# A change to a kernel

A Trainium2 kernel in Tile for eight cores. Each change is traced through the code before it is run; then its result is given, and at the end why.

## The inputs

From the reference program:

~~~python
kernel_name = 'mk_seq_postln_d1_jaxref_r8_f42381'
~~~

The reference program's inputs, by name, type and shape, before any split over the cores:

~~~text
L0_attn_hidden_states: bfloat16 [4, 512, 512]
L0_attn_wq: bfloat16 [512, 512]
L0_attn_bq: bfloat16 [512]
L0_attn_wk: bfloat16 [512, 512]
L0_attn_bk: bfloat16 [512]
L0_attn_wv: bfloat16 [512, 512]
L0_attn_bv: bfloat16 [512]
L0_attn_wl: bfloat16 [512, 512]
L0_attn_bl: bfloat16 [512]
L0_ffn_w1: bfloat16 [1376, 512]
L0_ffn_w2: bfloat16 [1376, 512]
L0_ffn_w3: bfloat16 [512, 1376]
~~~

## The kernel

This version passes the check below.

~~~python
import numpy as np
from concourse import mybir
from concourse.masks import make_identity
bf = mybir.dt.bfloat16
f32 = mybir.dt.float32
i16 = mybir.dt.int16
A = mybir.AluOpType
F = mybir.ActivationFunctionType
X = mybir.AxisListType.X
NF4 = np.array([-1.0, -0.6961928009986877, -0.5250730514526367, -0.39491748809814453,
                -0.28444138169288635, -0.18477343022823334, -0.09105003625154495, 0.0,
                0.07958029955625534, 0.16093020141124725, 0.24611230194568634,
                0.33791524171829224, 0.44070982933044434, 0.5626170039176941,
                0.7229568362236023, 1.0], dtype=np.float32)
BOUNDS = (NF4[:-1] + NF4[1:]) * np.float32(0.5)
KEY = 32767.0
GROUPS = [list(range(8))]
def _bf16(v):
    u = np.array(v, np.float32).view(np.uint32)
    u = (u + 0x7FFF + ((u >> 16) & 1)) & 0xFFFF0000
    return float(u.astype(np.uint32).view(np.float32))
def _steps():
    out = [None] * 15
    at = 0.0
    for k in range(7, 15):
        d = _bf16(float(NF4[k + 1]) - at)
        at += d
        out[k] = (float(BOUNDS[k]) * KEY, A.is_gt, d)
    at = 0.0
    for k in range(6, -1, -1):
        d = _bf16(float(NF4[k]) - at)
        at += d
        out[k] = (float(BOUNDS[k]) * KEY, A.is_le, d)
    return out
def input_shard_spec():
    a = ("core_a", "core_b", "hbm")
    return {
        "L0_attn_hidden_states": (("core_a", "core_b"), "hbm", None),
        "L0_ffn_w1": (None, a),
        "L0_ffn_w2": (None, a),
        "L0_ffn_w3": (a, None),
    }
def kernel(tc, ins, outs):
    nc = tc.nc
    V, S, P, T = nc.vector, nc.scalar, nc.gpsimd, nc.tensor
    x = ins["L0_attn_hidden_states"].rearrange("a s c -> (a s) c")
    w1, w2, w3 = ins["L0_ffn_w1"], ins["L0_ffn_w2"], ins["L0_ffn_w3"]
    out = outs[0].rearrange("a s c -> (a s) c")
    with tc.sbuf_pool(name="cst", bufs=1) as cst, tc.sbuf_pool(name="wk", bufs=2) as wk, \
            tc.sbuf_pool(name="stp", bufs=4) as stp, \
            tc.psum_pool(name="pd", bufs=3) as pd, tc.psum_pool(name="pq", bufs=1) as pq, \
            tc.psum_pool(name="ps", bufs=1) as ps:
        wa = cst.tile([128, 11, 2, 64], bf, name="wa")
        wb = cst.tile([128, 768], bf, name="wb")
        P.memset(wa[96:128, 10], 0.0)
        P.memset(wb[32:64, 640:768], 0.0)
        P.memset(wb[96:128, 640:768], 0.0)
        for i, w in enumerate((w1, w2)):
            nc.sync.dma_start(out=wa[:, 0:10, i, :], in_=w[0:1280, :].rearrange("(t p) c -> p t c", p=128))
            nc.scalar.dma_start(out=wa[0:96, 10, i, :], in_=w[1280:1376, :])
        w3f = w3.rearrange("d h -> (d h)").rearrange("(r f) -> r f", f=2752)
        nc.scalar.dma_start(out=wb[0:32, :], in_=w3f[:, 0:768])
        nc.scalar.dma_start(out=wb[32:64, 0:640], in_=w3f[:, 768:1408])
        nc.scalar.dma_start(out=wb[64:96, :], in_=w3f[:, 1344:2112])
        nc.scalar.dma_start(out=wb[96:128, 0:640], in_=w3f[:, 2112:2752])
        xT = cst.tile([128, 4, 256], bf, name="xT")
        nc.sync.dma_start_transpose(xT[:], x)
        xTp = cst.tile([128, 4, 2, 4, 32], bf, name="xTp")
        for n in range(4):
            P.tensor_copy(xTp[:, n], xT[:, n, :].rearrange("p (t j c) -> p t c j", t=2, c=4))
        wqkvT = []
        for n in ("q", "k", "v"):
            t = cst.tile([128, 4, 512], bf, name=f"w{n}T")
            nc.sync.dma_start_transpose(t[:], ins[f"L0_attn_w{n}"][:, :])
            wqkvT.append(t)
        xtok = cst.tile([128, 2, 512], bf, name="xtok")
        nc.sync.dma_start(out=xtok[:], in_=x.rearrange("(t p) c -> p t c", p=128))
        bias = cst.tile([128, 3, 512], bf, name="bias")
        P.memset(bias[:], 0.0)
        for i, n in enumerate(("q", "k", "v")):
            nc.sync.dma_start(out=bias[0:1, i, :], in_=ins[f"L0_attn_b{n}"].rearrange("(a n) -> a n", a=1))
        ident = cst.tile([128, 128], bf, name="ident")
        make_identity(nc, ident[:])
        one0 = cst.tile([128, 128], bf, name="one0")
        P.memset(one0[:], 0.0)
        P.memset(one0[0:1, :], 1.0)
        epsn = cst.tile([128, 2], f32, name="epsn")
        P.memset(epsn[:, 0:1], 1e-5)
        P.memset(epsn[:, 1:2], -0.5)
        qk = []
        for t in range(2):
            pair = []
            for n in range(2):
                z = cst.tile([128, 16, 32, 2], bf, name=f"qk{t}{n}")
                P.memset(z[:], 0.0)
                pair.append(z)
            qk.append(pair)
        v2 = []
        for t in range(2):
            z = cst.tile([128, 32, 18], bf, name=f"v2{t}")
            P.memset(z[:], 1.0)
            v2.append(z)
        steps = _steps()
        def keys(w, nblk, name):
            am = cst.tile([128, nblk], f32, name=f"am{name}")
            V.tensor_reduce(am[:], w, axis=X, op=A.max, apply_absolute_value=True)
            rc = cst.tile([128, nblk], f32, name=f"rc{name}")
            V.tensor_scalar(rc[:], am[:], 1.2e-38, None, op0=A.max)
            V.reciprocal(rc[:], rc[:])
            key = cst.tile([128, nblk, 64], i16, name=f"key{name}")
            V.scalar_tensor_tensor(key[:], w, KEY, rc[:].unsqueeze(2).broadcast_to([128, nblk, 64]),
                                   op0=A.mult, op1=A.mult)
            return am, key
        def dequant(w, nblk, name, banks):
            am, key = keys(w, nblk, name)
            kf = key[:].rearrange("p b c -> p (b c)")
            acc = [pd.tile([128, 512], f32, name=f"acc{name}{i}", tag="pd") for i in range(len(banks))]
            for n, (th, op, d) in enumerate(steps):
                s = stp.tile([128, nblk * 64], bf, name="step" + name)
                V.tensor_scalar(s[:], kf, th, d, op0=op, op1=A.mult)
                for i, (lo, hi) in enumerate(banks):
                    T.matmul(acc[i][:, 0:(hi - lo)], lhsT=ident[:], rhs=s[:, lo:hi], start=(n == 0), stop=(n == 14))
            dq = cst.tile([128, nblk, 64], bf, name=f"dq{name}")
            for i, (lo, hi) in enumerate(banks):
                b0, b1 = lo // 64, hi // 64
                V.tensor_tensor(out=dq[:, b0:b1, :], in0=acc[i][:, 0:(hi - lo)].rearrange("p (b c) -> p b c", c=64),
                                in1=am[:, b0:b1].unsqueeze(2).broadcast_to([128, b1 - b0, 64]), op=A.mult)
            return dq
        W12 = cst.tile([128, 8, 1376], bf, name="W12")
        W3T = cst.tile([128, 8, 11, 64], bf, name="W3T")
        dqa = dequant(wa[:].rearrange("p t w c -> p (t w) c"), 22, "a", [(0, 512), (512, 1024), (1024, 1408)])
        m12 = cst.tile([128, 1376], bf, name="m12")
        for c0, c1 in ((0, 4), (4, 8), (8, 11)):
            pt = pd.tile([128, 512], bf, name="pta", tag="pd")
            h0, h1 = 128 * c0, min(128 * c1, 1376)
            for t in range(c0, c1):
                k = 128 if t < 10 else 96
                T.transpose(pt[:, (t - c0) * 128:(t - c0) * 128 + k],
                            dqa[0:k, 2 * t:2 * t + 2, :].rearrange("p w c -> p (w c)"), ident[0:k, 0:k])
            S.copy(m12[:, h0:h1], pt[:, 0:h1 - h0])
        with tc.collective(replica_groups=GROUPS, shared_outs=[W12[:]], sems=1) as cc:
            inc = cc.remote_dma_broadcast_einops(W12[:], m12[:], remote_sem=cc.sems[0], repeat="R p f -> S p R f")
            cc.wait_inc(cc.sems[0], inc, acquire=[W12[:]])
        dqb = dequant(wb[:].rearrange("p (b c) -> p b c", c=64), 12, "b", [(0, 512), (512, 768)])
        db = dqb[:].rearrange("p b c -> p (b c)")
        m3 = cst.tile([128, 11, 64], bf, name="m3")
        P.memset(m3[96:128, 10, :], 0.0)
        m3v = m3[:].rearrange("p t (r b) -> p t b r", b=2)
        for b in range(2):
            pt = pd.tile([128, 512], bf, name="ptb", tag="pd")
            for xx in range(6):
                lo = xx * 128 + 32 * b
                m = min(128, 768 - lo)
                T.transpose(pt[0:m, xx * 64:(xx + 1) * 64], db[64 * b:64 * b + 64, lo:lo + m],
                            ident[64 * b:64 * b + 64, 64 * b:64 * b + 64])
            if b == 1:
                T.transpose(pt[96:128, 384:448], db[64:128, 0:32], ident[64:128, 64:128])
            pv = pt[:, 0:384].rearrange("p (x a r) -> p x a r", a=2, r=32)
            if b == 0:
                S.copy(m3v[:, 0:6, 0, :], pv[:, :, 0, :])
            else:
                S.copy(m3v[:, 0:5, 1, :], pv[:, 0:5, 0, :])
                S.copy(m3v[0:96, 5, 1, :], pv[0:96, 5, 0, :])
                S.copy(m3v[96:128, 5, 1, :], pt[96:128, 416:448])
            S.copy(m3v[:, 6:10, b, :], pv[:, 0:4, 1, :])
            S.copy(m3v[0:96, 10, b, :], pv[0:96, 4, 1, :])
        with tc.collective(replica_groups=GROUPS, shared_outs=[W3T[:]], sems=1) as cc:
            inc = cc.remote_dma_broadcast_einops(W3T[:].rearrange("p r t d -> p r (t d)"),
                                                 m3[:].rearrange("p t d -> p (t d)"),
                                                 remote_sem=cc.sems[0], repeat="R p f -> S p R f")
            cc.wait_inc(cc.sems[0], inc, acquire=[W3T[:]])
        x1s = []
        x1T = cst.tile([128, 8, 256], bf, name="x1T")
        def layernorm(r, o):
            st = wk.tile([128, 6], f32, name="st")
            V.bn_stats(st[:], r)
            mv = wk.tile([128, 2], f32, name="mv")
            V.bn_aggr(mv[:], st[:])
            rs = wk.tile([128, 1], f32, name="rs")
            P.tensor_tensor(out=rs[:], in0=mv[:, 1:2], in1=epsn[:, 0:1], op=A.add)
            P.tensor_tensor(out=rs[:], in0=rs[:], in1=epsn[:, 1:2], op=A.pow)
            V.tensor_scalar(o, r, mv[:, 0:1], rs[:], op0=A.subtract, op1=A.mult)
        for t in range(2):
            tok = slice(128 * t, 128 * t + 128)
            nat = xT[:, :, tok]
            prm = xTp[:, :, t].rearrange("p n c j -> p n (c j)")
            sc = []
            for n in range(3):
                pp = pq.tile([128, 512], f32, name="pqkv", tag="pq")
                for c in range(4):
                    T.matmul(pp[:], lhsT=nat[:, c] if n < 2 else prm[:, c], rhs=wqkvT[n][:, c, :],
                             start=(c == 0), stop=False)
                T.matmul(pp[:], lhsT=one0[:], rhs=bias[:, n, :], start=False, stop=True)
                if n < 2:
                    S.copy(qk[t][n][:, :, 0:16, :].rearrange("p a d b -> p a b d"),
                           pp[:].rearrange("p (a b d) -> p a b d", a=16, b=2))
                    z = wk.tile([128, 32, 32], bf, name=f"qkT{n}")
                    V.transpose(z[:].rearrange("p j h -> p (j h)").bitcast(f32).rearrange("p (j a) -> p a j", a=16),
                                qk[t][n][:].rearrange("p a d b -> p (a d b)").bitcast(f32).rearrange("p (a d) -> p a d", a=16))
                    sc.append(z)
                else:
                    vt = wk.tile([128, 512], bf, name="vt")
                    S.copy(vt[:], pp[:])
                    V.transpose(v2[t][:].rearrange("p j d -> p (j d)").bitcast(f32).rearrange("p (j d) -> p d j", d=9)[:, 0:8, :],
                                vt[:].bitcast(f32).rearrange("p (t d) -> p d t", d=8))
            qT, kT = sc
            big = ps.tile([128, 4, 512], f32, name="big", tag="ps")
            for m in range(8):
                for c in range(4):
                    for g in range(4):
                        gs = slice(32 * g, 32 * g + 32)
                        T.matmul(big[32 * c:32 * c + 32, g, 32 * m:32 * m + 32], lhsT=qT[gs, 4 * m + c, :],
                                 rhs=kT[gs, 4 * m + c, :], start=True, stop=True)
            sv = big[:, :, 0:256].rearrange("p g (m t) -> p g m t", t=32)
            mx = wk.tile([128, 4, 8], f32, name="mx")
            V.tensor_reduce(mx[:], sv, axis=X, op=A.max)
            df = wk.tile([128, 32, 32], f32, name="df")
            V.tensor_tensor(out=df[:].rearrange("p (g m) t -> p g m t", g=4), in0=sv,
                            in1=mx[:].unsqueeze(3).broadcast_to([128, 4, 8, 32]), op=A.subtract)
            pr = wk.tile([128, 16, 32, 2], bf, name="pr")
            S.activation(pr[:].rearrange("p a t b -> p a b t"), df[:].rearrange("p (a b) t -> p a b t", b=2),
                         F.Exp, scale=0.25)
            pT = wk.tile([128, 16, 32, 2], bf, name="pT")
            V.transpose(pT[:].rearrange("p a t b -> p (a t b)").bitcast(f32),
                        pr[:].rearrange("p a t b -> p (a t b)").bitcast(f32))
            for g in range(4):
                for m in range(8):
                    for c in range(4):
                        cs = slice(32 * c, 32 * c + 32)
                        j = 8 * g + m
                        T.matmul(big[32 * g:32 * g + 32, c, 256 + 17 * m:256 + 17 * m + 17], lhsT=pT[cs, j // 2, :, j % 2],
                                 rhs=v2[t][cs, j, 0:17], start=True, stop=True)
            cv = big[:, :, 256:392].rearrange("p c (m d) -> p c m d", d=17)
            rc = wk.tile([128, 4, 8], f32, name="rcs")
            V.reciprocal(rc[:], cv[:, :, :, 16])
            cn = wk.tile([128, 8, 4, 16], bf, name="cn")
            V.tensor_tensor(out=cn[:].rearrange("p m c d -> p c m d"), in0=cv[:, :, :, 0:16],
                            in1=rc[:].unsqueeze(3).broadcast_to([128, 4, 8, 16]), op=A.mult)
            ct = wk.tile([128, 512], bf, name="ct")
            V.transpose(ct[:].bitcast(f32).rearrange("p (h d) -> p d h", d=8),
                        cn[:].rearrange("p m c d -> p (m c d)").bitcast(f32).rearrange("p (j d) -> p d j", d=8))
            r = wk.tile([128, 512], f32, name="res")
            V.tensor_tensor(out=r[:], in0=ct[:], in1=xtok[:, t, :], op=A.add)
            x1 = cst.tile([128, 512], bf, name=f"x1{t}")
            layernorm(r[:], x1[:])
            x1s.append(x1)
            pt = pd.tile([128, 8, 128], bf, name="ptx", tag="pd")
            xd = wk.tile([128, 8, 2, 64], bf, name="xd")
            S.copy(xd[:], x1[:].rearrange("p (r c) -> p r c", c=64).unsqueeze(2).broadcast_to([128, 8, 2, 64]))
            for q in range(8):
                T.transpose(pt[:, q, :], xd[:, q].rearrange("p a c -> p (a c)"), ident[:])
            V.tensor_copy(x1T[:, :, tok], pt[:])
        po = [pd.tile([128, 512], f32, name=f"po{t}", tag="pd") for t in range(2)]
        for pi in range(6):
            tiles = [h for h in (2 * pi, 2 * pi + 1) if h < 11]
            gu = ps.tile([128, 4, 512], f32, name="gu", tag="ps")
            pg = gu[:, 2 * (pi % 2)]
            pu = gu[:, 2 * (pi % 2) + 1]
            n = len(tiles)
            mm = 128 if n == 2 else 96
            for i, h in enumerate(tiles):
                m = 128 if h < 10 else 96
                for q in range(8):
                    T.matmul(pg[0:m, 256 * i:256 * i + 256], lhsT=W12[0:64, q, 128 * h:128 * h + m], rhs=x1T[0:64, q, :],
                             start=(q == 0), stop=(q == 7))
                    T.matmul(pu[0:m, 256 * i:256 * i + 256], lhsT=W12[64:128, q, 128 * h:128 * h + m], rhs=x1T[64:128, q, :],
                             start=(q == 0), stop=(q == 7))
            sg = wk.tile([128, 512], bf, name="sg")
            S.activation(sg[0:mm, 0:256 * n], pg[0:mm, 0:256 * n], F.Silu)
            hT = wk.tile([128, 512], bf, name="hT")
            V.tensor_tensor(out=hT[0:mm, 0:256 * n], in0=sg[0:mm, 0:256 * n], in1=pu[0:mm, 0:256 * n], op=A.mult)
            for i, h in enumerate(tiles):
                m = 128 if h < 10 else 96
                for t in range(2):
                    T.matmul(po[t][:], lhsT=hT[0:m, 256 * i + 128 * t:256 * i + 128 * t + 128], rhs=W3T[0:m, :, h, :],
                             start=(h == 0), stop=(h == 10))
        every = cst.tile([128, 8, 2, 512], bf, name="every")
        ov = out.rearrange("(r t p) c -> p r t c", p=128, t=2)
        with tc.collective(replica_groups=GROUPS, shared_outs=[every[:]], sems=2) as cc:
            for t in range(2):
                r = wk.tile([128, 512], f32, name="res")
                V.tensor_tensor(out=r[:], in0=po[t][:], in1=x1s[t][:], op=A.add)
                y = wk.tile([128, 512], bf, name="y")
                layernorm(r[:], y[:])
                inc = cc.remote_dma_broadcast_einops(every[:, :, t, :], y[:], remote_sem=cc.sems[t], repeat="R p f -> S p R f")
            for t in range(2):
                cc.wait_inc(cc.sems[t], inc, acquire=[every[:, :, t, :]])
        for t in range(2):
            nc.sync.dma_start(out=ov[:, :, t, :], in_=every[:, :, t, :])
~~~

## The check

Each version is built for the chip and then run in the instruction-level simulator with its race detector on. The run must end, and the outputs must be finite and agree with the reference within bounds. A version can fail by a data race, a semaphore race, a deadlock, NaN or inf, wrong values, a read of memory that it has not written, or a refusal by the build. The simulator fills memory that was never written with NaN and refuses most reads of bytes that still belong to an earlier tile. Tile gives a tile its slot at its first write; tiles of one tag take their slots in the order in which the code first writes them, while other ready work may be reordered; a deadlock over slots is found when the kernel is built.

## Change 1, to the kernel above

~~~diff
--- before.py
+++ after.py
@@ -15,6 +15,8 @@
 BOUNDS = (NF4[:-1] + NF4[1:]) * np.float32(0.5)
 KEY = 32767.0
 GROUPS = [list(range(8))]
+ACT_A = (2, 5, 9, 12)
+ACT_B = (1, 4, 7, 9, 11, 13)
 def _bf16(v):
     u = np.array(v, np.float32).view(np.uint32)
     u = (u + 0x7FFF + ((u >> 16) & 1)) & 0xFFFF0000
@@ -42,248 +44,424 @@
     }
 def kernel(tc, ins, outs):
     nc = tc.nc
+    E = mybir.EngineType
+    with tc.sbuf_pool(name="cst", bufs=1) as cst, tc.sbuf_pool(name="wk", bufs=2) as wk, \
+            tc.sbuf_pool(name="stp", bufs=6) as stp, tc.psum_pool(name="pp", bufs=1) as pp, \
+            tc.manual_schedule(engines={E.PE, E.Activation, E.DVE, E.Pool, E.SP}):
+        _body(tc, ins, outs, cst, wk, stp, pp)
+def _body(tc, ins, outs, cst, wk, stp, pp):
+    nc = tc.nc
     V, S, P, T = nc.vector, nc.scalar, nc.gpsimd, nc.tensor
     x = ins["L0_attn_hidden_states"].rearrange("a s c -> (a s) c")
     w1, w2, w3 = ins["L0_ffn_w1"], ins["L0_ffn_w2"], ins["L0_ffn_w3"]
     out = outs[0].rearrange("a s c -> (a s) c")
-    with tc.sbuf_pool(name="cst", bufs=1) as cst, tc.sbuf_pool(name="wk", bufs=2) as wk, \
-            tc.sbuf_pool(name="stp", bufs=4) as stp, \
-            tc.psum_pool(name="pd", bufs=3) as pd, tc.psum_pool(name="pq", bufs=1) as pq, \
-            tc.psum_pool(name="ps", bufs=1) as ps:
-        wa = cst.tile([128, 11, 2, 64], bf, name="wa")
-        wb = cst.tile([128, 768], bf, name="wb")
-        P.memset(wa[96:128, 10], 0.0)
-        P.memset(wb[32:64, 640:768], 0.0)
-        P.memset(wb[96:128, 640:768], 0.0)
-        for i, w in enumerate((w1, w2)):
-            nc.sync.dma_start(out=wa[:, 0:10, i, :], in_=w[0:1280, :].rearrange("(t p) c -> p t c", p=128))
-            nc.scalar.dma_start(out=wa[0:96, 10, i, :], in_=w[1280:1376, :])
-        w3f = w3.rearrange("d h -> (d h)").rearrange("(r f) -> r f", f=2752)
-        nc.scalar.dma_start(out=wb[0:32, :], in_=w3f[:, 0:768])
-        nc.scalar.dma_start(out=wb[32:64, 0:640], in_=w3f[:, 768:1408])
-        nc.scalar.dma_start(out=wb[64:96, :], in_=w3f[:, 1344:2112])
-        nc.scalar.dma_start(out=wb[96:128, 0:640], in_=w3f[:, 2112:2752])
-        xT = cst.tile([128, 4, 256], bf, name="xT")
-        nc.sync.dma_start_transpose(xT[:], x)
-        xTp = cst.tile([128, 4, 2, 4, 32], bf, name="xTp")
-        for n in range(4):
-            P.tensor_copy(xTp[:, n], xT[:, n, :].rearrange("p (t j c) -> p t c j", t=2, c=4))
-        wqkvT = []
-        for n in ("q", "k", "v"):
-            t = cst.tile([128, 4, 512], bf, name=f"w{n}T")
-            nc.sync.dma_start_transpose(t[:], ins[f"L0_attn_w{n}"][:, :])
-            wqkvT.append(t)
-        xtok = cst.tile([128, 2, 512], bf, name="xtok")
-        nc.sync.dma_start(out=xtok[:], in_=x.rearrange("(t p) c -> p t c", p=128))
-        bias = cst.tile([128, 3, 512], bf, name="bias")
-        P.memset(bias[:], 0.0)
-        for i, n in enumerate(("q", "k", "v")):
-            nc.sync.dma_start(out=bias[0:1, i, :], in_=ins[f"L0_attn_b{n}"].rearrange("(a n) -> a n", a=1))
-        ident = cst.tile([128, 128], bf, name="ident")
-        make_identity(nc, ident[:])
-        one0 = cst.tile([128, 128], bf, name="one0")
-        P.memset(one0[:], 0.0)
-        P.memset(one0[0:1, :], 1.0)
-        epsn = cst.tile([128, 2], f32, name="epsn")
-        P.memset(epsn[:, 0:1], 1e-5)
-        P.memset(epsn[:, 1:2], -0.5)
-        qk = []
-        for t in range(2):
-            pair = []
-            for n in range(2):
-                z = cst.tile([128, 16, 32, 2], bf, name=f"qk{t}{n}")
-                P.memset(z[:], 0.0)
-                pair.append(z)
-            qk.append(pair)
-        v2 = []
-        for t in range(2):
-            z = cst.tile([128, 32, 18], bf, name=f"v2{t}")
-            P.memset(z[:], 1.0)
-            v2.append(z)
-        steps = _steps()
-        def keys(w, nblk, name):
-            am = cst.tile([128, nblk], f32, name=f"am{name}")
-            V.tensor_reduce(am[:], w, axis=X, op=A.max, apply_absolute_value=True)
-            rc = cst.tile([128, nblk], f32, name=f"rc{name}")
-            V.tensor_scalar(rc[:], am[:], 1.2e-38, None, op0=A.max)
-            V.reciprocal(rc[:], rc[:])
-            key = cst.tile([128, nblk, 64], i16, name=f"key{name}")
-            V.scalar_tensor_tensor(key[:], w, KEY, rc[:].unsqueeze(2).broadcast_to([128, nblk, 64]),
-                                   op0=A.mult, op1=A.mult)
-            return am, key
-        def dequant(w, nblk, name, banks):
-            am, key = keys(w, nblk, name)
-            kf = key[:].rearrange("p b c -> p (b c)")
-            acc = [pd.tile([128, 512], f32, name=f"acc{name}{i}", tag="pd") for i in range(len(banks))]
-            for n, (th, op, d) in enumerate(steps):
-                s = stp.tile([128, nblk * 64], bf, name="step" + name)
-                V.tensor_scalar(s[:], kf, th, d, op0=op, op1=A.mult)
-                for i, (lo, hi) in enumerate(banks):
-                    T.matmul(acc[i][:, 0:(hi - lo)], lhsT=ident[:], rhs=s[:, lo:hi], start=(n == 0), stop=(n == 14))
-            dq = cst.tile([128, nblk, 64], bf, name=f"dq{name}")
-            for i, (lo, hi) in enumerate(banks):
-                b0, b1 = lo // 64, hi // 64
-                V.tensor_tensor(out=dq[:, b0:b1, :], in0=acc[i][:, 0:(hi - lo)].rearrange("p (b c) -> p b c", c=64),
-                                in1=am[:, b0:b1].unsqueeze(2).broadcast_to([128, b1 - b0, 64]), op=A.mult)
-            return dq
-        W12 = cst.tile([128, 8, 1376], bf, name="W12")
-        W3T = cst.tile([128, 8, 11, 64], bf, name="W3T")
-        dqa = dequant(wa[:].rearrange("p t w c -> p (t w) c"), 22, "a", [(0, 512), (512, 1024), (1024, 1408)])
-        m12 = cst.tile([128, 1376], bf, name="m12")
-        for c0, c1 in ((0, 4), (4, 8), (8, 11)):
-            pt = pd.tile([128, 512], bf, name="pta", tag="pd")
-            h0, h1 = 128 * c0, min(128 * c1, 1376)
-            for t in range(c0, c1):
-                k = 128 if t < 10 else 96
-                T.transpose(pt[:, (t - c0) * 128:(t - c0) * 128 + k],
-                            dqa[0:k, 2 * t:2 * t + 2, :].rearrange("p w c -> p (w c)"), ident[0:k, 0:k])
-            S.copy(m12[:, h0:h1], pt[:, 0:h1 - h0])
-        with tc.collective(replica_groups=GROUPS, shared_outs=[W12[:]], sems=1) as cc:
-            inc = cc.remote_dma_broadcast_einops(W12[:], m12[:], remote_sem=cc.sems[0], repeat="R p f -> S p R f")
-            cc.wait_inc(cc.sems[0], inc, acquire=[W12[:]])
-        dqb = dequant(wb[:].rearrange("p (b c) -> p b c", c=64), 12, "b", [(0, 512), (512, 768)])
-        db = dqb[:].rearrange("p b c -> p (b c)")
-        m3 = cst.tile([128, 11, 64], bf, name="m3")
-        P.memset(m3[96:128, 10, :], 0.0)
-        m3v = m3[:].rearrange("p t (r b) -> p t b r", b=2)
-        for b in range(2):
-            pt = pd.tile([128, 512], bf, name="ptb", tag="pd")
-            for xx in range(6):
-                lo = xx * 128 + 32 * b
-                m = min(128, 768 - lo)
-                T.transpose(pt[0:m, xx * 64:(xx + 1) * 64], db[64 * b:64 * b + 64, lo:lo + m],
-                            ident[64 * b:64 * b + 64, 64 * b:64 * b + 64])
-            if b == 1:
-                T.transpose(pt[96:128, 384:448], db[64:128, 0:32], ident[64:128, 64:128])
-            pv = pt[:, 0:384].rearrange("p (x a r) -> p x a r", a=2, r=32)
-            if b == 0:
-                S.copy(m3v[:, 0:6, 0, :], pv[:, :, 0, :])
+    steps = _steps()
+    def banks(b, n, name, dt=f32):
+        return pp.tile([128, n, 512 if dt == f32 else 1024], dt, name=name, offset=2048 * b)
+    wa = cst.tile([128, 2, 11, 64], bf, name="wa")
+    for i, w in enumerate((w1, w2)):
+        nc.sync.dma_start(out=wa[0:96, i, :, :], in_=w[0:1056, :].rearrange("(p t) c -> p t c", t=11))
+        nc.scalar.dma_start(out=wa[96:128, i, 0:10, :], in_=w[1056:1376, :].rearrange("(p t) c -> p t c", t=10))
+    xT = cst.tile([128, 4, 256], bf, name="xT")
+    nc.sync.dma_start_transpose(xT[:], x)
+    wqkvT = []
+    for n in ("q", "k", "v"):
+        t = cst.tile([128, 4, 512], bf, name=f"w{n}T")
+        nc.sync.dma_start_transpose(t[:], ins[f"L0_attn_w{n}"][:, :])
+        wqkvT.append(t)
+    bias = cst.tile([1, 3, 512], bf, name="bias")
+    for i, n in enumerate(("q", "k", "v")):
+        nc.scalar.dma_start(out=bias[0:1, i, :], in_=ins[f"L0_attn_b{n}"].rearrange("(a n) -> a n", a=1))
+    wb = cst.tile([128, 26, 32], bf, name="wb")
+    V.memset(wb[:], 0.0)
+    w3f = w3.rearrange("d h -> (d h)").rearrange("(r f) -> r f", f=2752)
+    wbf = wb[:].rearrange("p b c -> p (b c)")
+    nc.scalar.dma_start(out=wbf[0:32, 32:800], in_=w3f[:, 0:768])
+    nc.scalar.dma_start(out=wbf[32:64, 0:832], in_=w3f[:, 1344:2176])
+    nc.scalar.dma_start(out=wbf[64:96, 32:672], in_=w3f[:, 768:1408])
+    nc.scalar.dma_start(out=wbf[96:128, 0:640], in_=w3f[:, 2112:2752])
+    xtok = cst.tile([128, 2, 512], bf, name="xtok")
+    nc.sync.dma_start(out=xtok[:], in_=x.rearrange("(t p) c -> p t c", p=128))
+    warm = cst.tile([128, 1], f32, name="warm")
+    V.memset(warm[:], 0.0)
+    S.activation(warm[:], warm[:], F.Exp)
+    ident = cst.tile([128, 128], bf, name="ident")
+    make_identity(nc, ident[:])
+    P.memset(wa[96:128, :, 10, :], 0.0)
+    one0 = cst.tile([1, 128], bf, name="one0")
+    V.memset(one0[:], 1.0)
+    ones = cst.tile([128, 128], bf, name="ones")
+    V.memset(ones[:], 1.0)
+    nhalf = cst.tile([128, 1], f32, name="nhalf")
+    V.memset(nhalf[:], -0.5)
+    thr = cst.tile([128, 15], f32, name="thr")
+    scaled = {}
+    for k in sorted(set(ACT_A) | set(ACT_B)):
+        V.memset(thr[:, k:k + 1], -steps[k][0])
+        scaled[k] = cst.tile([128, 128], bf, name=f"sc{k}")
+        V.tensor_scalar(scaled[k][:], ident[:], abs(steps[k][2]) * 0.5, None, op0=A.mult)
+    basis = {}
+    for name, ks in (("a", ACT_A), ("b", ACT_B)):
+        base = sum(steps[k][2] * 0.5 for k in ks)
+        hi = _bf16(base)
+        lo = _bf16(base - hi)
+        basis[name] = []
+        for n, v in enumerate((hi, lo)):
+            if v != 0.0:
+                z = cst.tile([128, 128], bf, name=f"base{name}{n}")
+                V.tensor_scalar(z[:], ident[:], v, None, op0=A.mult)
+                basis[name].append(z)
+    qk = []
+    for t in range(2):
+        pair = []
+        for n in range(2):
+            z = cst.tile([128, 16, 32, 2], bf, name=f"qk{t}{n}")
+            P.memset(z[:].rearrange("p a d b -> p a (d b)")[:, :, 32:64], 0.0)
+            pair.append(z)
+        qk.append(pair)
+    v2 = []
+    for t in range(2):
+        z = cst.tile([128, 32, 18], bf, name=f"v2{t}")
+        P.memset(z[:, :, 16:18], 1.0)
+        v2.append(z)
+    class Dequant:
+        def __init__(self, name, keyf, width, act, matmuls, pool):
+            self.name, self.keyf, self.width, self.mm, self.pool = name, keyf, width, matmuls, pool
+            self.dve = [k for k in range(15) if k not in act]
+            self.act = list(act)
+            self.left = len(basis[name]) + 15
+            self.n = 0
+        def _acc(self, src, eye):
+            self.mm(src, eye, self.n == 0, self.n == self.left - 1)
+            self.n += 1
+        def base(self):
+            for z in basis[self.name]:
+                self._acc(None, z)
+        def step(self, n=1):
+            for _ in range(n):
+                k = self.dve.pop(0)
+                th, op, d = steps[k]
+                src = self.pool.tile([128, self.width], bf, name="step" + self.name)
+                V.tensor_scalar(src[:], self.keyf, th, d, op0=op, op1=A.mult)
+                self._acc(src, ident)
+        def sign(self):
+            k = self.act.pop(0)
+            src = self.pool.tile([128, self.width], bf, name="step" + self.name)
+            S.activation(src[:], self.keyf, F.Sign, bias=thr[:, k:k + 1])
+            return lambda: self._acc(src, scaled[k])
+    W12 = cst.tile([128, 8, 1376], bf, name="W12")
+    W3T = cst.tile([128, 8, 11, 64], bf, name="W3T")
+    every = cst.tile([128, 8, 2, 512], bf, name="every")
+    ama = cst.tile([128, 11, 2], bf, name="ama")
+    keya = cst.tile([128, 11, 2, 64], i16, name="keya")
+    amrep = cst.tile([128, 11, 2, 64], bf, name="amrep")
+    rca = cst.tile([128, 11, 2], f32, name="rca")
+    for w in range(2):
+        V.tensor_reduce(ama[:, :, w], wa[:, w], axis=X, op=A.max, apply_absolute_value=True)
+        V.tensor_scalar(rca[:, :, w], ama[:, :, w], 1.2e-38, None, op0=A.max)
+        V.reciprocal(rca[:, :, w], rca[:, :, w])
+    for w in range(2):
+        V.scalar_tensor_tensor(keya[:, :, w, :], wa[:, w], KEY, rca[:, :, w].unsqueeze(2).broadcast_to([128, 11, 64]),
+                               op0=A.mult, op1=A.mult)
+    xTp = cst.tile([128, 4, 2, 4, 32], bf, name="xTp")
+    P.tensor_copy(amrep[:].rearrange("p t w c -> p (t w) c"),
+                  ama[:].rearrange("p t w -> p (t w)").unsqueeze(2).broadcast_to([128, 22, 64]))
+    for n in range(4):
+        P.tensor_copy(xTp[:, n], xT[:, n, :].rearrange("p (t j c) -> p t c j", t=2, c=4))
+    D = banks(0, 4, "Da")
+    def mm_a(src, eye, start, stop):
+        for t in range(11):
+            for i in range(4):
+                p = slice(32 * i, 32 * i + 32)
+                T.matmul(D[:, i, 32 * t:32 * t + 32], lhsT=ones[p, :] if src is None else src[p, 128 * t:128 * t + 128],
+                         rhs=eye[p, p], start=start, stop=stop)
+    x1s, x1T = [None, None], cst.tile([128, 2, 8, 128], bf, name="x1T")
+    def layernorm(r, o):
+        st = wk.tile([128, 6], f32, name="st")
+        V.bn_stats(st[:], r)
+        mv = wk.tile([128, 2], f32, name="mv")
+        V.bn_aggr(mv[:], st[:])
+        ve = wk.tile([128, 1], f32, name="ve")
+        V.tensor_scalar(ve[:], mv[:, 1:2], 1e-5, None, op0=A.add)
+        rs = wk.tile([128, 1], f32, name="rs")
+        P.tensor_tensor(out=rs[:], in0=ve[:], in1=nhalf[:], op=A.pow)
+        return lambda: V.tensor_scalar(o, r, mv[:, 0:1], rs[:], op0=A.subtract, op1=A.mult)
+    class Attention:
+        def __init__(self, t, qb):
+            self.t, self.qb, self.qkT = t, qb, [None, None]
+        def proj(self, n):
+            t = self.t
+            ps = banks(self.qb[n], 1, f"pqkv{t}{n}")[:, 0]
+            for c in range(4):
+                l = xT[:, c, 128 * t:128 * t + 128] if n < 2 else xTp[:, c, t].rearrange("p c j -> p (c j)")
+                T.matmul(ps, lhsT=l, rhs=wqkvT[n][:, c, :], start=(c == 0), stop=False)
+            T.matmul(ps, lhsT=one0[:], rhs=bias[:, n, :], start=False, stop=True)
+            self.ps = ps
+        def evict(self, n):
+            t, ps = self.t, self.ps
+            if n < 2:
+                S.copy(qk[t][n][:, :, 0:16, :].rearrange("p a d b -> p a b d"),
+                       ps.rearrange("p (a b d) -> p a b d", a=16, b=2))
             else:
-                S.copy(m3v[:, 0:5, 1, :], pv[:, 0:5, 0, :])
-                S.copy(m3v[0:96, 5, 1, :], pv[0:96, 5, 0, :])
-                S.copy(m3v[96:128, 5, 1, :], pt[96:128, 416:448])
-            S.copy(m3v[:, 6:10, b, :], pv[:, 0:4, 1, :])
-            S.copy(m3v[0:96, 10, b, :], pv[0:96, 4, 1, :])
-        with tc.collective(replica_groups=GROUPS, shared_outs=[W3T[:]], sems=1) as cc:
-            inc = cc.remote_dma_broadcast_einops(W3T[:].rearrange("p r t d -> p r (t d)"),
-                                                 m3[:].rearrange("p t d -> p (t d)"),
-                                                 remote_sem=cc.sems[0], repeat="R p f -> S p R f")
-            cc.wait_inc(cc.sems[0], inc, acquire=[W3T[:]])
-        x1s = []
-        x1T = cst.tile([128, 8, 256], bf, name="x1T")
-        def layernorm(r, o):
-            st = wk.tile([128, 6], f32, name="st")
-            V.bn_stats(st[:], r)
-            mv = wk.tile([128, 2], f32, name="mv")
-            V.bn_aggr(mv[:], st[:])
-            rs = wk.tile([128, 1], f32, name="rs")
-            P.tensor_tensor(out=rs[:], in0=mv[:, 1:2], in1=epsn[:, 0:1], op=A.add)
-            P.tensor_tensor(out=rs[:], in0=rs[:], in1=epsn[:, 1:2], op=A.pow)
-            V.tensor_scalar(o, r, mv[:, 0:1], rs[:], op0=A.subtract, op1=A.mult)
-        for t in range(2):
-            tok = slice(128 * t, 128 * t + 128)
-            nat = xT[:, :, tok]
-            prm = xTp[:, :, t].rearrange("p n c j -> p n (c j)")
-            sc = []
-            for n in range(3):
-                pp = pq.tile([128, 512], f32, name="pqkv", tag="pq")
-                for c in range(4):
-                    T.matmul(pp[:], lhsT=nat[:, c] if n < 2 else prm[:, c], rhs=wqkvT[n][:, c, :],
-                             start=(c == 0), stop=False)
-                T.matmul(pp[:], lhsT=one0[:], rhs=bias[:, n, :], start=False, stop=True)
-                if n < 2:
-                    S.copy(qk[t][n][:, :, 0:16, :].rearrange("p a d b -> p a b d"),
-                           pp[:].rearrange("p (a b d) -> p a b d", a=16, b=2))
-                    z = wk.tile([128, 32, 32], bf, name=f"qkT{n}")
-                    V.transpose(z[:].rearrange("p j h -> p (j h)").bitcast(f32).rearrange("p (j a) -> p a j", a=16),
-                                qk[t][n][:].rearrange("p a d b -> p (a d b)").bitcast(f32).rearrange("p (a d) -> p a d", a=16))
-                    sc.append(z)
-                else:
-                    vt = wk.tile([128, 512], bf, name="vt")
-                    S.copy(vt[:], pp[:])
-                    V.transpose(v2[t][:].rearrange("p j d -> p (j d)").bitcast(f32).rearrange("p (j d) -> p d j", d=9)[:, 0:8, :],
-                                vt[:].bitcast(f32).rearrange("p (t d) -> p d t", d=8))
-            qT, kT = sc
-            big = ps.tile([128, 4, 512], f32, name="big", tag="ps")
+                self.vt = wk.tile([128, 512], bf, name="vt")
+                S.copy(self.vt[:], ps)
+        def turn(self, n):
+            t = self.t
+            if n < 2:
+                z = wk.tile([128, 32, 32], bf, name=f"qkT{n}")
+                V.transpose(z[:].rearrange("p j h -> p (j h)").bitcast(f32).rearrange("p (j a) -> p a j", a=16),
+                            qk[t][n][:].rearrange("p a d b -> p (a d b)").bitcast(f32).rearrange("p (a d) -> p a d", a=16))
+                self.qkT[n] = z
+            else:
+                V.transpose(v2[t][:].rearrange("p j d -> p (j d)").bitcast(f32).rearrange("p (j d) -> p d j", d=9)[:, 0:8, :],
+                            self.vt[:].bitcast(f32).rearrange("p (t d) -> p d t", d=8))
+        def scores(self, b):
+            self.big = big = banks(b, 4, f"big{self.t}")
+            qT, kT = self.qkT
             for m in range(8):
                 for c in range(4):
                     for g in range(4):
                         gs = slice(32 * g, 32 * g + 32)
                         T.matmul(big[32 * c:32 * c + 32, g, 32 * m:32 * m + 32], lhsT=qT[gs, 4 * m + c, :],
-                                 rhs=kT[gs, 4 * m + c, :], start=True, stop=True)
-            sv = big[:, :, 0:256].rearrange("p g (m t) -> p g m t", t=32)
-            mx = wk.tile([128, 4, 8], f32, name="mx")
-            V.tensor_reduce(mx[:], sv, axis=X, op=A.max)
-            df = wk.tile([128, 32, 32], f32, name="df")
-            V.tensor_tensor(out=df[:].rearrange("p (g m) t -> p g m t", g=4), in0=sv,
-                            in1=mx[:].unsqueeze(3).broadcast_to([128, 4, 8, 32]), op=A.subtract)
-            pr = wk.tile([128, 16, 32, 2], bf, name="pr")
-            S.activation(pr[:].rearrange("p a t b -> p a b t"), df[:].rearrange("p (a b) t -> p a b t", b=2),
-                         F.Exp, scale=0.25)
-            pT = wk.tile([128, 16, 32, 2], bf, name="pT")
-            V.transpose(pT[:].rearrange("p a t b -> p (a t b)").bitcast(f32),
-                        pr[:].rearrange("p a t b -> p (a t b)").bitcast(f32))
+                                 rhs=kT[gs, 4 * m + c, :], start=(m == 0), stop=False, skip_group_check=True)
+            self.sv = big[:, :, 0:256].rearrange("p g (m t) -> p g m t", t=32)
+        def rowmax(self):
+            self.mx = wk.tile([128, 4, 8], bf, name="mx")
+            V.tensor_reduce(self.mx[:], self.sv, axis=X, op=A.max, negate=True)
+        def submax(self):
             for g in range(4):
-                for m in range(8):
+                T.matmul(self.sv[:, g], lhsT=ident[:], rhs=self.mx[:, g, :].unsqueeze(2).broadcast_to([128, 8, 32]),
+                         start=False, stop=True, skip_group_check=True)
+        def exp(self):
+            self.pr = wk.tile([128, 16, 32, 2], bf, name="pr")
+            S.activation(self.pr[:].rearrange("p (g a) t b -> p g a b t", g=4),
+                         self.sv.rearrange("p g (a b) t -> p g a b t", b=2), F.Exp, scale=0.25)
+        def turn_p(self):
+            self.pT = wk.tile([128, 16, 32, 2], bf, name="pT")
+            V.transpose(self.pT[:].rearrange("p a t b -> p (a t b)").bitcast(f32),
+                        self.pr[:].rearrange("p a t b -> p (a t b)").bitcast(f32))
+        def context(self):
+            for m in range(8):
+                for g in range(4):
                     for c in range(4):
                         cs = slice(32 * c, 32 * c + 32)
                         j = 8 * g + m
-                        T.matmul(big[32 * g:32 * g + 32, c, 256 + 17 * m:256 + 17 * m + 17], lhsT=pT[cs, j // 2, :, j % 2],
-                                 rhs=v2[t][cs, j, 0:17], start=True, stop=True)
-            cv = big[:, :, 256:392].rearrange("p c (m d) -> p c m d", d=17)
+                        T.matmul(self.big[32 * g:32 * g + 32, c, 256 + 17 * m:256 + 17 * m + 17],
+                                 lhsT=self.pT[cs, j // 2, :, j % 2], rhs=v2[self.t][cs, j, 0:17],
+                                 start=True, stop=True, skip_group_check=True)
+        def normalize(self):
+            cv = self.big[:, :, 256:392].rearrange("p c (m d) -> p c m d", d=17)
             rc = wk.tile([128, 4, 8], f32, name="rcs")
             V.reciprocal(rc[:], cv[:, :, :, 16])
             cn = wk.tile([128, 8, 4, 16], bf, name="cn")
             V.tensor_tensor(out=cn[:].rearrange("p m c d -> p c m d"), in0=cv[:, :, :, 0:16],
                             in1=rc[:].unsqueeze(3).broadcast_to([128, 4, 8, 16]), op=A.mult)
-            ct = wk.tile([128, 512], bf, name="ct")
-            V.transpose(ct[:].bitcast(f32).rearrange("p (h d) -> p d h", d=8),
+            self.ct = wk.tile([128, 512], bf, name="ct")
+            V.transpose(self.ct[:].bitcast(f32).rearrange("p (h d) -> p d h", d=8),
                         cn[:].rearrange("p m c d -> p (m c d)").bitcast(f32).rearrange("p (j d) -> p d j", d=8))
-            r = wk.tile([128, 512], f32, name="res")
-            V.tensor_tensor(out=r[:], in0=ct[:], in1=xtok[:, t, :], op=A.add)
-            x1 = cst.tile([128, 512], bf, name=f"x1{t}")
-            layernorm(r[:], x1[:])
-            x1s.append(x1)
-            pt = pd.tile([128, 8, 128], bf, name="ptx", tag="pd")
-            xd = wk.tile([128, 8, 2, 64], bf, name="xd")
-            S.copy(xd[:], x1[:].rearrange("p (r c) -> p r c", c=64).unsqueeze(2).broadcast_to([128, 8, 2, 64]))
+        def residual(self, b):
+            t = self.t
+            self.r = banks(b, 1, f"res{t}")[:, 0]
+            T.matmul(self.r, lhsT=ident[:], rhs=xtok[:, t, :], start=True, stop=False)
+            T.matmul(self.r, lhsT=ident[:], rhs=self.ct[:], start=False, stop=True)
+        def norm(self):
+            x1s[self.t] = cst.tile([128, 512], bf, name=f"x1{self.t}")
+            self.fin = layernorm(self.r, x1s[self.t][:])
+        def turn_x(self, b):
+            t = self.t
+            self.pt = banks(b, 1, f"ptx{t}", bf)[:, 0].rearrange("p (q k) -> p q k", q=8)
             for q in range(8):
-                T.transpose(pt[:, q, :], xd[:, q].rearrange("p a c -> p (a c)"), ident[:])
-            V.tensor_copy(x1T[:, :, tok], pt[:])
-        po = [pd.tile([128, 512], f32, name=f"po{t}", tag="pd") for t in range(2)]
-        for pi in range(6):
-            tiles = [h for h in (2 * pi, 2 * pi + 1) if h < 11]
-            gu = ps.tile([128, 4, 512], f32, name="gu", tag="ps")
-            pg = gu[:, 2 * (pi % 2)]
-            pu = gu[:, 2 * (pi % 2) + 1]
-            n = len(tiles)
-            mm = 128 if n == 2 else 96
-            for i, h in enumerate(tiles):
-                m = 128 if h < 10 else 96
-                for q in range(8):
-                    T.matmul(pg[0:m, 256 * i:256 * i + 256], lhsT=W12[0:64, q, 128 * h:128 * h + m], rhs=x1T[0:64, q, :],
+                for u in range(2):
+                    T.transpose(self.pt[64 * u:64 * u + 64, q, :], x1s[t][:, 64 * q:64 * q + 64], ident[:])
+            S.copy(x1T[:, t], self.pt)
+    hTs = [cst.tile([128, 11, 128], bf, name=f"hT{t}") for t in range(2)]
+    HT = ((0, 4), (4, 8), (8, 11))
+    def up_mm(t, n, b):
+        h0, h1 = HT[n]
+        gu = banks(b, 2, f"gu{t}{n}")
+        for h in range(h0, h1):
+            m = 128 if h < 10 else 96
+            cols = slice(128 * (h - h0), 128 * (h - h0) + 128)
+            for q in range(8):
+                for u in range(2):
+                    us = slice(64 * u, 64 * u + 64)
+                    T.matmul(gu[0:m, u, cols], lhsT=W12[us, q, 128 * h:128 * h + m], rhs=x1T[us, t, q, :],
                              start=(q == 0), stop=(q == 7))
-                    T.matmul(pu[0:m, 256 * i:256 * i + 256], lhsT=W12[64:128, q, 128 * h:128 * h + m], rhs=x1T[64:128, q, :],
-                             start=(q == 0), stop=(q == 7))
+        return gu
+    def up_act(t, n, gu):
+        h0, h1 = HT[n]
+        for a, b2, m in ((h0, h1, 128),) if h1 < 11 else ((h0, 10, 128), (10, 11, 96)):
+            cs = slice(128 * (a - h0), 128 * (b2 - h0))
             sg = wk.tile([128, 512], bf, name="sg")
-            S.activation(sg[0:mm, 0:256 * n], pg[0:mm, 0:256 * n], F.Silu)
-            hT = wk.tile([128, 512], bf, name="hT")
-            V.tensor_tensor(out=hT[0:mm, 0:256 * n], in0=sg[0:mm, 0:256 * n], in1=pu[0:mm, 0:256 * n], op=A.mult)
-            for i, h in enumerate(tiles):
-                m = 128 if h < 10 else 96
-                for t in range(2):
-                    T.matmul(po[t][:], lhsT=hT[0:m, 256 * i + 128 * t:256 * i + 128 * t + 128], rhs=W3T[0:m, :, h, :],
-                             start=(h == 0), stop=(h == 10))
-        every = cst.tile([128, 8, 2, 512], bf, name="every")
-        ov = out.rearrange("(r t p) c -> p r t c", p=128, t=2)
-        with tc.collective(replica_groups=GROUPS, shared_outs=[every[:]], sems=2) as cc:
-            for t in range(2):
-                r = wk.tile([128, 512], f32, name="res")
-                V.tensor_tensor(out=r[:], in0=po[t][:], in1=x1s[t][:], op=A.add)
-                y = wk.tile([128, 512], bf, name="y")
-                layernorm(r[:], y[:])
-                inc = cc.remote_dma_broadcast_einops(every[:, :, t, :], y[:], remote_sem=cc.sems[t], repeat="R p f -> S p R f")
-            for t in range(2):
-                cc.wait_inc(cc.sems[t], inc, acquire=[every[:, :, t, :]])
-        for t in range(2):
-            nc.sync.dma_start(out=ov[:, :, t, :], in_=every[:, :, t, :])
+            S.activation(sg[0:m, cs], gu[0:m, 0, cs], F.Silu)
+            V.tensor_tensor(out=hTs[t][0:m, a:b2, :].rearrange("p h k -> p (h k)"), in0=sg[0:m, cs],
+                            in1=gu[0:m, 1, cs], op=A.mult)
+    def down(t, b):
+        po = banks(b, 1, f"po{t}")[:, 0]
+        T.matmul(po, lhsT=ident[:], rhs=x1s[t][:], start=True, stop=False)
+        for h in range(11):
+            m = 128 if h < 10 else 96
+            T.matmul(po, lhsT=hTs[t][0:m, h, :], rhs=W3T[0:m, :, h, :], start=False, stop=(h == 10))
+        y = wk.tile([128, 512], bf, name="y")
+        layernorm(po, y[:])()
+        return y
+    qa = Dequant("a", keya[:].rearrange("p t w c -> p (t w c)"), 1408, ACT_A, mm_a, stp)
+    a0, a1 = Attention(0, (4, 5, 4)), Attention(1, (2, 3, 2))
+    qa.base()
+    s = qa.sign()
+    qa.step(2)
+    a0.proj(0)
+    qa.step(2)
+    s()
+    s = qa.sign()
+    a0.evict(0)
+    ptm = banks(6, 2, "ptm", bf)
+    for t in range(11):
+        T.transpose(ptm[:, t // 8, 128 * (t % 8):128 * (t % 8) + 128],
+                    amrep[:, t].rearrange("p w c -> p (w c)"), ident[:])
+    amT = ptm[:].rearrange("p b (t q) -> p (b t) q", q=128)
+    qa.step(2)
+    a0.proj(1)
+    s()
+    s = qa.sign()
+    a0.evict(1)
+    qa.step(2)
+    s()
+    s = qa.sign()
+    qa.step(3)
+    a0.proj(2)
+    a0.turn(0)
+    a0.evict(2)
+    with tc.collective(replica_groups=GROUPS, shared_outs=[W12[:], W3T[:], every[:]], sems=5) as cc:
+        def broadcast(dst, src, n):
+            inc = cc.remote_dma_broadcast_einops(dst, src, remote_sem=cc.sems[n], repeat="R p f -> S p R f")
+            return lambda: cc.wait_inc(cc.sems[n], inc, acquire=[dst])
+        halves = cst.tile([128, 26], bf, name="halves")
+        V.tensor_reduce(halves[:], wb[:], axis=X, op=A.max, apply_absolute_value=True)
+        a0.turn(1)
+        amb = cst.tile([128, 26], bf, name="amb")
+        V.memset(amb[:], 0.0)
+        for i in range(4):
+            p = slice(32 * i, 32 * i + 32)
+            o, n = (1, 12) if i % 2 == 0 else (0, 13)
+            hv = halves[p, o:o + 2 * n].rearrange("p (k j) -> p k j", j=2)
+            V.tensor_tensor(out=amb[p, o:o + 2 * n].rearrange("p (k j) -> p k j", j=2),
+                            in0=hv[:, :, 0].unsqueeze(2).broadcast_to([32, n, 2]),
+                            in1=hv[:, :, 1].unsqueeze(2).broadcast_to([32, n, 2]), op=A.max)
+        rcb = cst.tile([128, 26], f32, name="rcb")
+        V.tensor_scalar(rcb[:], amb[:], 1.2e-38, None, op0=A.max)
+        V.reciprocal(rcb[:], rcb[:])
+        a0.scores(4)
+        s()
+        m12 = cst.tile([128, 1376], bf, name="m12")
+        def scale_a(i0, i1):
+            nt = 11 if i1 < 4 else 10
+            h = 352 * i0
+            V.tensor_tensor(out=m12[:, h:h + (i1 - i0) * 32 * nt].rearrange("p (i q u) -> p i u q", i=i1 - i0, u=nt),
+                            in0=D[:, i0:i1, 0:32 * nt].rearrange("p i (u q) -> p i u q", q=32),
+                            in1=amT[:, 0:nt, 32 * i0:32 * i1].rearrange("p u (i q) -> p i u q", q=32), op=A.mult)
+        scale_a(0, 2)
+        g0 = broadcast(W12[:, :, 0:704], m12[:, 0:704], 0)
+        scale_a(2, 3)
+        scale_a(3, 4)
+        g1 = broadcast(W12[:, :, 704:1376], m12[:, 704:1376], 1)
+        g0()
+        g1()
+        keyb = cst.tile([128, 26, 32], i16, name="keyb")
+        V.scalar_tensor_tensor(keyb[:], wb[:], KEY, rcb[:].unsqueeze(2).broadcast_to([128, 26, 32]),
+                               op0=A.mult, op1=A.mult)
+        amrb = cst.tile([128, 26, 32], bf, name="amrb")
+        P.tensor_copy(amrb[:], amb[:].unsqueeze(2).broadcast_to([128, 26, 32]))
+        D3 = banks(0, 2, "Db")
+        WIN = [(0, n) for n in range(6)] + [(1, n) for n in range(5)]
+        def mm_b(src, eye, start, stop):
+            for n in range(6):
+                for a in range(2):
+                    if (a, n) in WIN:
+                        p = slice(64 * a, 64 * a + 64)
+                        T.matmul(D3[:, a, 64 * n:64 * n + 64],
+                                 lhsT=ones[p, :] if src is None else src[p, 32 + 128 * n:160 + 128 * n],
+                                 rhs=eye[p, p], start=start, stop=stop)
+        qb = Dequant("b", keyb[:].rearrange("p b c -> p (b c)"), 832, ACT_B, mm_b, stp)
+        a0.turn(2)
+        a0.rowmax()
+        sb = qb.sign()
+        a0.submax()
+        a1.proj(0)
+        a0.exp()
+        a1.evict(0)
+        qb.base()
+        qb.step(2)
+        sb()
+        a1.proj(1)
+        a0.turn_p()
+        sb = qb.sign()
+        a0.context()
+        a1.evict(1)
+        qb.step(1)
+        a1.turn(0)
+        sb()
+        sb = qb.sign()
+        a1.proj(2)
+        a0.normalize()
+        a1.evict(2)
+        a0.residual(3)
+        qb.step(2)
+        a1.turn(1)
+        sb()
+        sb = qb.sign()
+        a0.norm()
+        qb.step(1)
+        a1.scores(4)
+        a0.fin()
+        a0.turn_x(2)
+        a1.turn(2)
+        a1.rowmax()
+        sb()
+        sb = qb.sign()
+        qb.step(3)
+        a1.submax()
+        a1.exp()
+        sb()
+        sb = qb.sign()
+        pmb = banks(3, 1, "pmb", bf)[:, 0, 0:704].rearrange("p (n d) -> p n d", d=64)
+        amTb = cst.tile([128, 11, 64], bf, name="amTb")
+        amv = amrb[:].rearrange("p b c -> p (b c)")
+        for k, (a, n) in enumerate(WIN):
+            p = slice(64 * a, 64 * a + 64)
+            T.transpose(pmb[:, k, :], amv[p, 32 + 128 * n:160 + 128 * n], ident[p, p])
+        S.copy(amTb[:], pmb)
+        a1.turn_p()
+        a1.context()
+        sb()
+        m3 = cst.tile([128, 11, 64], bf, name="m3")
+        for a, (k0, k1) in enumerate(((0, 6), (6, 11))):
+            V.tensor_tensor(out=m3[:, k0:k1, :].rearrange("p k (r b) -> p k b r", b=2),
+                            in0=D3[:, a, 0:64 * (k1 - k0)].rearrange("p (k b r) -> p k b r", b=2, r=32),
+                            in1=amTb[:, k0:k1, :].rearrange("p k (b r) -> p k b r", b=2), op=A.mult)
+        g3 = broadcast(W3T[:].rearrange("p r t d -> p r (t d)"), m3[:].rearrange("p t d -> p (t d)"), 2)
+        g3()
+        a1.normalize()
+        a1.residual(3)
+        a1.norm()
+        u0 = up_mm(0, 0, 0)
+        a1.fin()
+        a1.turn_x(2)
+        u1 = up_mm(0, 1, 4)
+        up_act(0, 0, u0)
+        u2 = up_mm(0, 2, 6)
+        up_act(0, 1, u1)
+        up_act(0, 2, u2)
+        u0 = up_mm(1, 0, 0)
+        y0 = down(0, 2)
+        broadcast(every[:, :, 0, :], y0[:], 3)()
+        up_act(1, 0, u0)
+        u1 = up_mm(1, 1, 4)
+        up_act(1, 1, u1)
+        u2 = up_mm(1, 2, 6)
+        up_act(1, 2, u2)
+        y1 = down(1, 3)
+        broadcast(every[:, :, 1, :], y1[:], 4)()
+    ov = out.rearrange("(r t p) c -> p r t c", p=128, t=2)
+    for t in range(2):
+        nc.sync.dma_start(out=ov[:, :, t, :], in_=every[:, :, t, :])
~~~

### Trace

1. Hunks in diff order.
 - Constants `ACT_A`, `ACT_B`: which of the 15 steps run on the scalar engine.
 - `kernel` opens `cst`, `wk`, `stp` (bufs 6) and one PSUM pool `pp`, under `tc.manual_schedule` for five engines. `banks(b, n, ...)` places a tile of n banks at `offset=2048 * b`.
 - Loads: `wa` becomes [128, 2, 11, 64], `wb` [128, 26, 32], `bias` and `one0` one partition.
 - `Dequant`: DVE steps plus Sign steps, with `mm_a` into `D` (banks 0-3) and `mm_b` into `D3` (banks 0-1).
 - `Attention`: projections on banks 4, 5 or 2, 3; `scores(4)` on banks 4-7; the row maximum subtracted by matmul; residual by matmul.
 - `ptm`: transposed block maxima, banks 6-7. `scale_a` writes `m12`.
 - One collective with five semaphores; FFN per token half; stores.

2. Loads. `wa[0:96]` takes 1056 rows as 96 x 11, and `wa[96:128, i, 0:10]` takes 320 rows as 32 x 10. The sum is 1376. The gap `wa[96:128, :, 10, :]` is zeroed by the Pool memset before `tensor_reduce` reads it. `wb` is memset whole, and the four loads that follow overlap it and are ordered after it. `nhalf`, `thr` and `ones` are filled by V before use. Nothing that is read is left unwritten here.

3. Step counts. For "a", 15 - 4 = 11 DVE steps; the calls are 2 + 2 + 2 + 2 + 3 = 11. There are four `sign()` calls and four `s()` calls. For "b", 9 DVE steps: 2 + 1 + 2 + 1 + 3 = 9, with six signs. `left` is `len(basis[name]) + 15`, so the last accumulation carries `stop`. For "a" that last one is the fourth `s()`, and its place matters below.

4. Scores and written bits. `start=(m == 0)` in bank g, quadrant c clears that bank x quadrant. Trips m = 1..7 find clear bits and overwrite, and `submax` with `start=False` then adds minus the maximum where the bits are set. Row tile g always goes to bank g, so different row tiles never meet in one bank. Context uses row tile c with bank c. This part is right, and rounding the maximum to bf16 cancels in the softmax.

5. Same question for `mm_a`: `T.matmul(D[:, i, 32 * t:32 * t + 32], ..., start=start, stop=stop)`. At n = 0, `start` is True for every t from 0 to 10. The Trainium skill's PSUM page states that a first matmul clears the bits of the whole 2 KiB bank on the quadrants written. So t = 1 clears the bits of columns 0-31, t = 10 clears those of 0-319, and only 320-351 stay set. At n = 1, t = 0..9 overwrite instead of adding, which loses the base term. For "a" the base is about (-0.130 - 0.094 + 0.085 + 0.122) / 2, near -0.008. For "b" it is about 0.079, lost in windows 0-4 of bank 0 and 0-3 of bank 1. This is a value fault on a chip, if the kernel gets as far as running there; whether it exceeds the bound is not fixed by the printed lines.

6. Lifetime of `ptm`. `ptm = banks(6, 2, "ptm", bf)` occupies bytes 12288 to 16383 of each partition. Eleven transposes fill it, and `amT = ptm[:].rearrange(...)` is only a view. No line copies it to SBUF (the "b" path does copy, with `S.copy(amTb[:], pmb)`). Its readers are the three `scale_a` calls, through `in1=amT[:, 0:nt, ...]`.

7. Who else takes banks 6-7 before those reads? `a0.scores(4)` does `banks(b, 4, f"big{self.t}")`, offset 8192, four banks: 4, 5, 6, 7. Its first trip m = 0, c = 0 writes g = 0..3, so g = 2 is bank 6 and g = 3 is bank 7. The order in the code is `a0.scores(4)`, `s()`, then `scale_a(0, 2)`, `scale_a(2, 3)`, `scale_a(3, 4)`. The new tile's first write therefore stands before the old tile's last reads.

8. Could the overlap be resolved by waiting? Tile gives `big0` its place at its first write, which needs `ptm` released, and the release depends on all accessors of `ptm`, `scale_a(3, 4)` included. `scale_a` also reads `D`, whose last accumulation is the fourth `s()`, on PE. Under the manual schedule PE takes its instructions in code order, so that `s()` stands behind `scores`. The chain is: scores (PE) waits for `scale_a` (DVE), `scale_a` waits for the last `mm_a` (PE), and that one is queued behind scores. It is a cycle.

9. Does something break the cycle? If PE could be reordered, `s()` could go first, but `engines={E.PE, ...}` holds PE in the manual order. The Sign source of that `s()` is on the scalar engine and does not help. No earlier evacuation of `ptm` exists. The cycle does not depend on timing.

10. Second look at `scale_a`: `in0=D[...]` and `in1=amT[...]` are both PSUM. The Trainium skill's PSUM page says a VectorE instruction may take at most one tensor input from PSUM, and that with two the second reads as zeros with no error reported. That is illegal for the operand. Whether the builder refuses it is not shown; if it did, refusal would come when the instruction is created, ahead of scheduling.

11. Remaining places. `D3` on banks 0-1 and a1's projections on 2-3 come after the `D` reads. `a0.residual(3)` follows a1's eviction of bank 3. `a1.scores(4)` follows `a0.normalize`. `pmb` on bank 3 follows `a0.fin()`, the last reader of `res0`. `up_mm` completes each column group before opening the next in its bank. `u2` takes banks 6-7 after a1's context was read. These orders agree with their reuse.

12. Weighing. Three faults stand: the two-PSUM operand of `scale_a`, the lost base through repeated `start`, and the slot cycle of steps 7-8. The last is certain on every schedule and is found while the kernel is built, before any value is computed. A refusal over the operand or over interleaved groups is the main alternative. The forecast is a deadlock over banks 6-7 between `ptm` and `big0`.

Verdict before the run: it deadlocks (chance of passing: 4 in 100).

### Result

The version was refused by the build.

~~~text
AssertionError: tensor_tensor: in0 and in1 cannot both be in PSUM; an instruction reads at most one non-scalar input from PSUM (copy one to SBUF first)
~~~

## Trying a fix

Step 10 found it: in `scale_a`, `in0` is `D` and `in1` is `amT`, a view of `ptm`, so the `tensor_tensor` takes two PSUM inputs. An SBUF copy of `ptm` before `a0.scores(4)` mends the operand and also releases the banks of steps 7 and 8.

~~~diff
--- before.py
+++ after.py
@@ -171,9 +171,15 @@
     D = banks(0, 4, "Da")
     def mm_a(src, eye, start, stop):
+        if src is None:
+            for i in range(4):
+                p = slice(32 * i, 32 * i + 32)
+                T.matmul(D[:, i, 0:352].rearrange("p (t q) -> p t q", q=32), lhsT=ones[p, :],
+                         rhs=eye[p, p].unsqueeze(1).broadcast_to([32, 11, 32]), start=start, stop=stop)
+            return
         for t in range(11):
             for i in range(4):
                 p = slice(32 * i, 32 * i + 32)
-                T.matmul(D[:, i, 32 * t:32 * t + 32], lhsT=ones[p, :] if src is None else src[p, 128 * t:128 * t + 128],
-                         rhs=eye[p, p], start=start, stop=stop)
+                T.matmul(D[:, i, 32 * t:32 * t + 32], lhsT=src[p, 128 * t:128 * t + 128],
+                         rhs=eye[p, p], start=(start and t == 0), stop=(stop and t == 10))
     x1s, x1T = [None, None], cst.tile([128, 2, 8, 128], bf, name="x1T")
     def layernorm(r, o):
@@ -320,5 +326,6 @@
         T.transpose(ptm[:, t // 8, 128 * (t % 8):128 * (t % 8) + 128],
                     amrep[:, t].rearrange("p w c -> p (w c)"), ident[:])
-    amT = ptm[:].rearrange("p b (t q) -> p (b t) q", q=128)
+    amT = cst.tile([128, 11, 128], bf, name="amT")
+    S.copy(amT[:], ptm[:].rearrange("p b (t q) -> p (b t) q", q=128)[:, 0:11, :])
     qa.step(2)
     a0.proj(1)
@@ -376,4 +383,11 @@
         WIN = [(0, n) for n in range(6)] + [(1, n) for n in range(5)]
         def mm_b(src, eye, start, stop):
+            if src is None:
+                for a in range(2):
+                    p = slice(64 * a, 64 * a + 64)
+                    k = 6 - a
+                    T.matmul(D3[:, a, 0:64 * k].rearrange("p (n q) -> p n q", q=64), lhsT=ones[p, :],
+                             rhs=eye[p, p].unsqueeze(1).broadcast_to([64, k, 64]), start=start, stop=stop)
+                return
             for n in range(6):
                 for a in range(2):
@@ -381,6 +395,6 @@
                         p = slice(64 * a, 64 * a + 64)
                         T.matmul(D3[:, a, 64 * n:64 * n + 64],
-                                 lhsT=ones[p, :] if src is None else src[p, 32 + 128 * n:160 + 128 * n],
-                                 rhs=eye[p, p], start=start, stop=stop)
+                                 lhsT=src[p, 32 + 128 * n:160 + 128 * n],
+                                 rhs=eye[p, p], start=(start and n == 0), stop=(stop and n == 5 - a))
         qb = Dequant("b", keyb[:].rearrange("p b c -> p (b c)"), 832, ACT_B, mm_b, stp)
         a0.turn(2)
~~~

`scale_a` now reads one PSUM input, and `scores(4)` waits only for the scalar copy of `ptm`, which stands before it. One wide base matmul per bank starts each sum over all its columns, so step 5's base is kept. The copy adds 2816 bytes per partition. The risk lies in lines never built before, such as `rowmax` with `negate=True`, the broadcasts on one collective, and the check of open matmul groups. Chance of passing: 66 in 100.

The patched version failed with a data race.

~~~text
concourse.bass_interp.WorkerRaceCondition: Worker process crashed during simulation: 1 (exit code 1), 5 (exit code 1)
Worker 1 raised bass_rust.PsumBankConflict: PSUM bank conflict (core 0): PE WRITE(pmb_1637) and the earlier PE WRITE(pmb_1637) both use PSUM bank 3, partitions 0-31, and nothing orders them: the earlier instruction is PE instruction #2558 and engine PE is only synchronized with PE instructions through #2428. PSUM collision: two Tensor Engine matmuls from different row tiles (stationary operands at SBUF partitions 0 and 64, tiling mode 64x128) write the same PSUM bank quadrant (partitions 0-127 and 0-127) without ordering. The PE array runs different row tiles of one tiling mode concurrently; o [cut]
[cut]
~~~

### A second try, on top of the first

The run shows that the first fault is gone: the build accepts `scale_a`, and a second fault that it hid now shows. On core 0 a PE write of `pmb_1637` meets the earlier one, PE instruction #2558, in bank 3, while PE is synchronized only through #2428; the rest of the message is cut. `WIN` has six windows with `a` = 0 and five with `a` = 1, so `amv[p, ...]` starts at partition 0 for `k` up to 5 and at 64 from `k` = 6. All eleven transposes write `banks(3, 1, "pmb", bf)`, and queue order does not order different row tiles there. The repair is to give each row tile its own bank. Bank 2 is free by then, since `a0.turn_x(2)` has copied `ptx0` out, so banks 2 and 3 serve.

~~~diff
--- before.py
+++ after.py
@@ -439,11 +439,12 @@
         sb()
         sb = qb.sign()
-        pmb = banks(3, 1, "pmb", bf)[:, 0, 0:704].rearrange("p (n d) -> p n d", d=64)
+        pmb = banks(2, 2, "pmb", bf)[:, :, 0:384].rearrange("p a (n d) -> p a n d", d=64)
         amTb = cst.tile([128, 11, 64], bf, name="amTb")
         amv = amrb[:].rearrange("p b c -> p (b c)")
         for k, (a, n) in enumerate(WIN):
             p = slice(64 * a, 64 * a + 64)
-            T.transpose(pmb[:, k, :], amv[p, 32 + 128 * n:160 + 128 * n], ident[p, p])
-        S.copy(amTb[:], pmb)
+            T.transpose(pmb[:, a, n, :], amv[p, 32 + 128 * n:160 + 128 * n], ident[p, p])
+        S.copy(amTb[:, 0:6, :], pmb[:, 0])
+        S.copy(amTb[:, 6:11, :], pmb[:, 1, 0:5, :])
         a1.turn_p()
         a1.context()
~~~

Row tile 0 now writes bank 2 and row tile 64 bank 3, so no bank of `pmb` sees both, and the two copies read exactly the eleven written windows. Both banks are released before `a1.residual(3)` and `a1.turn_x(2)`. Scores, context, `mm_a`, `mm_b` and `up_mm` already pair each row tile with one bank. What remains is a later race in the collective, or values out of bounds from the bf16 row maximum. Chance of passing: 77 in 100.

The patched version passed the check.

The run confirms the whole patch for the check; it was not run on a chip. It cures both faults shown. It gives up `ptm` as a direct operand for 2816 bytes of SBUF, and `pmb` must now also wait for the copy of `ptx0`. No run tested the wide base matmuls alone. The first forecast's "`scores(4)` waits only for the scalar copy" is false: it also needs `a0.turn(1)` and the emptied projection banks.

## Why change 1 failed

The first fault is decided by the one-input limit for VectorE, which the Trainium skill's PSUM page gives. It counts the memory behind an operand, and a `rearrange` leaves that memory unchanged. The original kernel scaled by `am`, an SBUF tile.

The second fault has another rule. The same page says that two TensorE writes from different row tiles of one tiling mode into one bank and quadrant collide, and that software has to keep them apart. The PE array can run both at once, and Tile adds nothing beyond queue order between two TensorE accesses to one bank within one tile.

In the change, each `a` of `WIN` picks a row tile, yet `pmb` gave both one bank and the same 128 output partitions. The original kernel allocated a `ptb` tile inside its loop over `b`, so each tile took its transposes from one row tile and the `S.copy` calls emptied it.

On a chip. The build refuses this version, so no program exists and nothing reaches a chip.

The trace in hindsight. Step 10 reached the cause of the build's refusal but left it open: "Whether the builder refuses it is not shown". Step 12 then ranked the cycle first because it "is found while the kernel is built". Step 10 itself said that a refusal would come when the instruction is created, ahead of scheduling. The stated one-input limit and that order pointed to a refusal by the build.

The cycle of steps 7-9 was not run, because the build stopped earlier. The patched version lacks it: the `S.copy` is the last reader of `ptm` and stands before `a0.scores(4)`.

Step 5's lost base was not run either. The patched version writes each base term with one wide matmul per bank, and its later matmuls carry no `start`. With the steps as `_steps` rounds them, the sums are about -0.0085 and 0.0784. For "b" `base()` adds two terms, so the step is not exact there: only the first, 0.078125, would be lost.

Step 11 cleared `pmb` only by lifetime and did not ask which row tiles write it. The run after the first try showed that race, which step 12's count of three faults lacks. Step 12's forecast of a deadlock was false as well.

To carry over. Follow each tensor operand of a VectorE instruction through its views to its pool, and count the PSUM inputs: at most one is allowed. For matmuls and transposes, also check whether different row tiles write one bank and quadrant with only queue order between them. Rank an operand whose refusal comes when the instruction is created ahead of a fault that needs scheduling to appear.
